# A change to a kernel

A Trainium2 kernel in raw Bass. Each change is traced through the code before it is run; then its result is given, and at the end why.

## The inputs

From the reference program:

~~~python
kernel_name = 'mk_flamingo_gated_d1_seqx_r4_c8a348'
~~~

The reference program's inputs, by name, type and shape:

~~~text
x: float32 [4, 512, 256]
ctx_1024: float32 [4, 512, 256]
g_xattn: float32 [1]
g_ffn: float32 [1]
L0_xattn_wq: float32 [1024, 256]
L0_xattn_wk: float32 [1024, 256]
L0_xattn_wv: float32 [1024, 256]
L0_xattn_wo: float32 [256, 1024]
L0_ffn_shared_up: float32 [2, 128, 256]
L0_ffn_shared_down: float32 [2, 256, 128]
L0_ffn_routed_up: float32 [16, 128, 256]
L0_ffn_routed_down: float32 [16, 256, 128]
L0_ffn_router_w: float32 [16, 256]
~~~

## The kernel

This version passes the check below. Parts that the changes do not touch are left out, as marked.

~~~python
from contextlib import ExitStack
import numpy as np
from concourse import mybir
F32 = mybir.dt.float32
F32R = mybir.dt.float32r
ALU = mybir.AluOpType
ACT = mybir.ActivationFunctionType
AX_X = mybir.AxisListType.X
P = 128
B, L, D = 4, 512, 256
H, DH, W = 16, 64, 64
QUAD = 32
ROPE_BASE = 10000.0
KC = D // P
TT = L // P
G = 4
GD = G * DH
GROUPS = H // G
UNITS = B * GROUPS
CHUNKS = UNITS * G
NS, NR, TOPK = 2, 16, 4
NE = NS + NR
SENT = 8 - TOPK
EPS = 1e-5
SCALE = float(DH) ** -0.5
MASKED = -1e30
PIECE = KC * D
WPIECES = 4 * GROUPS
RAW = 4
WARM_UP = 3
EARLY = 7
def products(stationary, moving):
    (sh, sl), (mh, ml) = stationary, moving
    return ((sh, mh), (sh, ml), (sl, mh))
def build(nc, x_d, ctx_d, gx_d, gf_d, w_d, e_d, rw_d, cos_d, sin_d, mask_d, ident_d, out_d):
    with ExitStack() as ctx:
        def sb(name, shape, dt=F32):
            return ctx.enter_context(nc.sbuf_tensor(name, shape, dt))
        def sem(name):
            return ctx.enter_context(nc.semaphore(name))
        x = sb("x", [P, B, TT, D])
# ... lines 42 to 47 left out
        cos = sb("cos", [P, L])
        sin = sb("sin", [P, L])
        mask = sb("mask", [P, 2, P])
        ident = sb("ident", [P, P])
        xn = sb("xn", [P, TT, D])
        stats = sb("stats", [P, TT, 6])
        mv = sb("mv", [P, TT, 2])
        vare = sb("vare", [P, TT])
        rstd = sb("rstd", [P, TT])
        mhalf = sb("mhalf", [P, TT])
        gates_in = sb("gates_in", [P, 2])
        tg = sb("tg", [P, 2])
        rw = sb("rw", [P, KC, NR])
        rw_parts = sb("rw_parts", [P, KC, 2, NR], F32R)
        sizes = dict(swap=(2, 2, L), qT=(2, 2, L), kT=(2, 2, W + L), spare=(1, 2, 896),
                     v_al=(2, TT, GD), v_sh=(2, TT, GD))
        arena = sb("arena", [P, sum(int(np.prod(s)) for s in sizes.values())])
        cuts, at = {}, 0
        for name, (a, b, c) in sizes.items():
            cuts[name] = arena[:, at:at + a * b * c].rearrange("p (a b c) -> p a b c", a=a, b=b)
            at += a * b * c
        idle = cuts["spare"][:, 0, 0, 0:L]
        swap = cuts["swap"]
        qT, kT = cuts["qT"], cuts["kT"]
        v_al, v_sh = cuts["v_al"], cuts["v_sh"]
        gate_bc = arena[:, 0:NR * L].rearrange("p (e n) -> p e n", e=NR)
        sneg = sb("sneg", [P, 2, TT, P])
        prob = sb("prob", [P, 3, TT, P])
        pT = sb("pT", [P, 4, TT, P])
        nmax = sb("nmax", [P, 4, TT])
        rsum = sb("rsum", [P, 4, TT])
        rinv = sb("rinv", [P, 2, TT])
        oTh = sb("oTh", [P, 2, L], F32R)
        oTl = sb("oTl", [P, 2, L], F32R)
        act_g = sneg[:, :, :, :].rearrange("p a t c -> p a (t c)")
        act_f = prob[:, :, :, :].rearrange("p a t c -> p a (t c)")
        lmax = sb("lmax", [P, TT])
        lex = sb("lex", [P, TT, NR])
        lexp = sb("lexp", [P, TT, NR])
        lsum = sb("lsum", [P, TT])
        linv = sb("linv", [P, TT])
        pr = sb("pr", [P, TT, NR + SENT])
        top = sb("top", [P, TT, 8])
        rep = sb("rep", [P, TT, NR + SENT])
        gate = sb("gate", [P, TT, NR])
        gT = craw[0:NR, 0, :]
        gT_d = nc.dram_tensor("gate_scratch", (B, NR, L), F32).ap()
        ring = [ctx.enter_context(nc.psum_tensor(f"ring{i}", [P, 2, L], F32)) for i in range(2)]
        psS = [ctx.enter_context(nc.psum_tensor(f"psS{i}", [P, TT, P], F32)) for i in range(2)]
        psT = ctx.enter_context(nc.psum_tensor("psT", [P, TT, P], F32))
        psO = ctx.enter_context(nc.psum_tensor("psO", [P, L], F32))
# ... lines 99 to 116 left out
        qk_swap = [sem("q_swap"), sem("k_swap")]
        qk_mul = [sem("q_mul"), sem("k_mul")]
        qk_rot = [sem("q_rot"), sem("k_rot")]
        v_pe, v_out = sem("v_pe"), sem("v_out")
        v_in = [sem(f"v_in{i}") for i in range(2)]
        s_pe, s_max, s_exp = sem("s_pe"), sem("s_max"), sem("s_exp")
        s_inv, s_norm = sem("s_inv"), sem("s_norm")
        p_pe, p_out = sem("p_pe"), sem("p_out")
# ... lines 125 to 133 left out
        def slot(i):
            return i if i < NE else i - NE
        def expert_piece(e):
            return WPIECES + e
        prologue = [("ctx", 0), ("w", 0), ("stat", 0), ("w", 1), ("norm", 0), ("w", 2), ("k", 0),
                    ("v", 0), ("xT", 0), ("warm", 2), ("w", 3), ("w", 4), ("q", 0), ("w", 5), ("w", 6),
                    ("k", 1), ("warm", 3)]
        steps = []
        for c in range(CHUNKS + 4):
            u, k = divmod(c, 4)
            b, g = divmod(u, GROUPS)
            jobs = []
            if k == 0 and u + 1 < UNITS:
                jobs.append(("q", u + 1))
            if k == 1 and 1 <= u and u + 1 < UNITS:
                jobs.append(("k", u + 1))
            if (u, k) == (0, 1) or (k == 2 and 1 <= u and u + 1 < UNITS):
                jobs.append(("v", u + 1))
            if k == 2 and g == 2 and b + 1 < B:
                jobs.append(("xT", b + 1))
            if k == 3 and u >= 1:
                jobs.append(("y", u - 1))
            if k == 3 and g == 2 and b + 1 < B:
                jobs.append(("ctx", b + 1))
            if (u, k) == (0, 1):
                jobs.append(("w", EARLY))
            if u == 0 and k in (3,):
                jobs.append(("warm", 1))
            if u < 2 and k >= 2:
                jobs += [("w", 8 + 4 * u + 2 * (k - 2)), ("w", 9 + 4 * u + 2 * (k - 2))]
            if k == 3 and g == 1 and b + 1 < B:
                jobs.append(("stat", b + 1))
            if k == 0 and g == 2 and b + 1 < B:
                jobs.append(("norm", b + 1))
            jobs += {(UNITS - 3, 1): [("stat", B)], (UNITS - 3, 3): [("norm", B)],
                     (UNITS - 2, 3): [("xT", B)], (UNITS - 1, 0): [("r", 0)],
                     (UNITS - 1, 1): [("pick", 0)],
                     (UNITS - 1, 2): [("gT", 0)]}.get((u, k), [])
            if (u, k) == (UNITS - 4, 0):
                jobs += [("w", expert_piece(e)) for e in range(NS)]
            if UNITS - 2 <= u < UNITS:
                jobs.append(("w", expert_piece(NS + 4 * (u - (UNITS - 2)) + k)))
            if u == UNITS:
                jobs.append(("spread", k))
            if u == UNITS and 1 <= k <= NS:
                jobs.append(("expert", k - 1))
            steps.append((c, jobs))
        attended = {2 * p + 4: p for p in range(CHUNKS // 2)}
        experts = [(b, e) for b in range(B) for e in range(NE)]
        N = len(experts)
        after = {n: [] for n in range(N + 2)}
        for e in range(NS + 8, NE):
            after[e - 8].append(("w", expert_piece(e)))
        for b in range(B - 1):
            for e, kind in ((5, "stat"), (6, "norm"), (8, "xT"), (10, "r"), (12, "pick"), (14, "gT")):
                after[b * NE + e].append((kind, b + 1 + (B if kind in ("stat", "norm", "xT") else 0)))
            after[b * NE + 14] += [("spread", 4 * (b + 1) + quarter) for quarter in range(4)]
        for b in range(B):
            after[b * NE + NE + 1].append(("z", b))
        in_ring = ("xT", "q", "k", "v", "y", "r", "gT")
        jobs_a = [j for jobs in [prologue] + [jobs for _, jobs in steps] for j in jobs]
        ring_jobs = [j for j in jobs_a if j[0] in in_ring and j != ("xT", 0)]
        ring_at = {j: n - len(ring_jobs) % 2 for n, j in enumerate(ring_jobs)}
        def banks(job):
            if job in ring_at:
                r = ring[ring_at[job] % 2]
                return [r[:, 0, :], r[:, 1, :]]
            return [psT[:, :, :].rearrange("p t c -> p (t c)"),
                    psO[:, :]]
        def both_banks(job):
            return ring[ring_at[job] % 2]
        def rotated(u, pair=1):
            return pair + 1 if u == 0 else u + 2
        def rotations(u):
            if u == 0:
                return [(rotated(0, pair), slice(pair, pair + 1)) for pair in range(2)]
            return [(rotated(u), slice(0, 2))]
        def released(job):
            kind, n = job
            return {"xT": (xT_lo, n + 1), "q": (qk_mul[0], rotated(n)), "k": (qk_mul[1], rotated(n)),
                    "v": (v_out, n + 1), "y": (y_out, n + 1),
                    "r": (r_sub, n + 1), "gT": (gT_out, n + 1)}[kind]
        def fillings(u):
            return u // 2 + 1
        def side(j):
            return 0 if j < B else (j - B) % 2
        def wait_w_lo(eng, i):
            if i < EARLY:
                eng.wait_ge(w_lo_v, i + 1)
            else:
                eng.wait_ge(w_lo_p, i - EARLY + 1)
        def wait_slot_free(eng, i):
            if i >= NE:
                g, m = divmod(slot(i), 4)
                eng.wait_ge(y_pe if m == 3 else v_pe, (B - 1) * GROUPS + g + 1)
        def gated_parts(n):
            if n < NS:
                return xTh[1][:, n, :], xTl[1][:, n, :]
            return oTh[:, n % 2, :], oTl[:, n % 2, :]
        def sums(b, half):
            if b % 2:
                return ring[1][:, half, :]
            return psS[half][:, :, :].rearrange("p t c -> p (t c)")
# ... lines 237 to 239 left out
        def _(sp):
            def load_piece(i):
                if i >= RAW:
                    sp.wait_ge(w_hi, i - RAW + 1)
                    wait_w_lo(sp, i - RAW)
                src = w_d[i] if i < WPIECES else e_d[i - WPIECES]
                sp.dma_start(raw[:, i % RAW, :], src).then_inc(in_raw[i % RAW], 16)
            def load_ctx(b):
                if b:
                    sp.wait_ge(c_lo, b)
                sp.dma_start(craw[:, :, :], ctx_d[b]).then_inc(in_ctx, 16)
            def shift_values(u):
                sp.wait_ge(v_out, u + 1)
                sp.dma_start(v_sh[W:P, u % 2, :, :], v_al[0:W, u % 2, :, :]).then_inc(v_in[u % 2], 16)
                sp.dma_start(v_sh[0:W, u % 2, 1:TT, :],
                             v_al[W:P, u % 2, 0:TT - 1, :]).then_inc(v_in[u % 2], 16)
            def spread_gates(n):
                b, quarter = divmod(n, 4)
                if quarter == 0:
                    sp.wait_ge(gT_out, b + 1)
                    sp.dma_start(gT_d[b], gT).then_inc(gT_dram, 16)
                    sp.wait_ge(gT_dram, 16 * (b + 1))
                for r in range(quarter * NR // 4, (quarter + 1) * NR // 4):
                    if b:
                        sp.wait_ge(f_mul, (b - 1) * NR + r + 1)
                    elif r == 0:
                        sp.wait_ge(s_pe, CHUNKS)
                    sp.dma_start(gate_bc[:, r, :],
                                 gT_d[b, r].partition_broadcast(P)).then_inc(gate_in[r], 16)
            load_ctx(0)
            load_piece(0)
            sp.dma_start(x[:, 0, :, :], x_d[0]).then_inc(in_x[0], 16)
            sp.dma_start(ident[:, :], ident_d).then_inc(in_ident, 16)
            load_piece(1)
            load_piece(2)
            sp.dma_start(cos[:, :], cos_d).then_inc(in_rope, 16)
            sp.dma_start(sin[:, :], sin_d).then_inc(in_rope, 16)
            load_piece(3)
            for dst, src in ((mask[:, :, :], mask_d), (rw[:, :, :], rw_d),
                             (gates_in[:, 0:1], gx_d.partition_broadcast(P)),
                             (gates_in[:, 1:2], gf_d.partition_broadcast(P))):
                sp.dma_start(dst, src).then_inc(in_const, 16)
            def store(b):
                for half in range(2):
                    sp.wait_ge(z_out, 2 * b + half + 1)
                    sp.dma_start(out_d[b][:, 2 * half:2 * half + 2, :],
                                 x[:, b, 2 * half:2 * half + 2, :]).then_inc(out_done, 16)
            def do(job):
                kind, n = job
                if kind == "w" and n + RAW < WPIECES + NE:
                    load_piece(n + RAW)
                elif kind == "q" and n % GROUPS == 0 and n // GROUPS + 1 < B:
                    b = n // GROUPS + 1
                    sp.dma_start(x[:, b, :, :], x_d[b]).then_inc(in_x[b], 16)
                    load_ctx(b)
                elif kind == "v":
                    shift_values(n)
                elif kind == "spread":
                    spread_gates(n)
                elif kind == "z":
                    store(n)
            for job in jobs_a + [j for n in range(NS, N + 2) for j in after[n]]:
                do(job)
            sp.wait_ge(out_done, 16 * 2 * B)
        @block.gpsimd
        def _(pool):
            links = [0]
            def link(ins):
                links[0] += 1
                ins.then_inc(pool_link, 1)
                pool.wait_ge(pool_link, links[0])
            pool.memset(idle[:, :], 0.0).then_inc(idle_set, 1)
            pool.memset(kT[:, :, :, 0:W], 0.0)
            pool.memset(v_sh[0:W, :, 0, :], 0.0)
            pool.memset(pr[:, :, NR:], -1.0)
            pool.memset(mhalf[:, :], -0.5).then_inc(pool_init, 1)
            pool.wait_ge(pool_init, 1)
            def do(job):
                kind, n = job
                if kind == "w" and n >= EARLY:
                    pool.wait_ge(w_hi, n + 1)
                    pool.tensor_tensor(wl[:, slot(n), :], raw[:, n % RAW, :],
                                       wh[:, slot(n), :].bitcast(F32),
                                       ALU.subtract).then_inc(w_lo_p, 1)
                elif kind == "ctx" and n:
                    pool.wait_ge(c_hi, n + 1)
                    pool.tensor_tensor(xTl[1][:, :, :], craw[:, :, :], xTh[1][:, :, :].bitcast(F32),
                                       ALU.subtract).then_inc(c_lo, 1)
                elif kind in "qk":
                    i = "qk".index(kind)
                    dst = qT[:, n % 2, :, :] if kind == "q" else kT[:, n % 2, :, W:]
                    if n == 0:
                        pool.wait_ge(in_rope, 32)
                    for done, pairs in rotations(n):
                        part = swap[:, i, pairs, :]
                        pool.wait_ge(qk_swap[i], done)
                        link(pool.tensor_tensor(part, part,
                                                sin[:, :].unsqueeze(1).to_broadcast(part.shape),
                                                ALU.mult))
                        pool.wait_ge(qk_mul[i], done)
                        pool.tensor_tensor(dst[:, pairs, :], dst[:, pairs, :], part,
                                           ALU.add).then_inc(qk_rot[i], 1)
                elif kind == "stat":
                    pool.wait_ge(ln_stat, n + 1)
                    link(pool.tensor_scalar(vare[:, :], mv[:, :, 1], EPS, None, ALU.add))
                    pool.tensor_tensor(rstd[:, :], vare[:, :], mhalf[:, :],
                                       ALU.pow).then_inc(ln_rstd, 1)
            for job in jobs_a + [j for n in range(NS, N + 2) for j in after[n]]:
                do(job)
        @block.scalar
        def _(act):
            def round_bank_pair(dst, job, ready, done):
                act.wait_ge(ready, job[1] + 1)
                two = banks(job)
                if job in ring_at:
                    act.activation(dst[:, :, :], both_banks(job)[:, :, :], ACT.Copy).then_inc(done, 1)
                else:
                    act.activation(dst[:, 0, :], two[0], ACT.Copy)
                    act.activation(dst[:, 1, :], two[1], ACT.Copy).then_inc(done, 1)
            def gelu(n):
                act.wait_ge(up_pe, n + 1)
                if n >= 2:
                    act.wait_ge(f_lo, n - 1)
                act.activation(act_g[:, n % 2, :], ring[0][:, n % 2, :],
                               ACT.Gelu).then_inc(f_gelu, 1)
            def round_gated(n):
                b, e = experts[n]
                if e < NS:
                    act.wait_ge(f_gelu, n + 1)
                else:
                    act.wait_ge(f_mul, b * NR + e - NS + 1)
                if n < NS:
                    act.wait_ge(v_pe, UNITS)
                elif n < NS + 2:
                    act.wait_ge(y_pe, UNITS)
                else:
                    act.wait_ge(down_pe, 2 * (n - 1))
                src = act_g if e < NS else act_f
                act.activation(gated_parts(n)[0], src[:, n % 2, :], ACT.Copy).then_inc(f_hi, 1)
            def expert(n):
                if n < N:
                    gelu(n)
                if 1 <= n <= N:
                    round_gated(n - 1)
            def do(job):
                kind, n = job
                if kind == "w":
                    act.wait_ge(in_raw[n % RAW], 16 * (n // RAW + 1))
                    wait_slot_free(act, n)
                    act.activation(wh[:, slot(n), :], raw[:, n % RAW, :], ACT.Copy).then_inc(w_hi, 1)
                elif kind == "ctx":
                    act.wait_ge(in_ctx, 16 * (n + 1))
                    if n:
                        act.wait_ge(v_pe, GROUPS * n)
                    act.activation(xTh[1][:, :, :], craw[:, :, :], ACT.Copy).then_inc(c_hi, 1)
                elif kind == "xT":
                    round_bank_pair(xTh[side(n)], job, xT_pe, xT_hi)
                elif kind == "v":
                    act.wait_ge(v_pe, n + 1)
                    if n >= 2:
                        act.wait_ge(oT_pe, 2 * (n - 1))
                        act.wait_ge(v_in[n % 2], 32 * (fillings(n) - 1))
                    act.activation(v_al[:, n % 2, :, :].rearrange("p t d -> p (t d)"),
                                   both_banks(job)[:, :, :].rearrange("p a n -> p (a n)"),
                                   ACT.Copy).then_inc(v_out, 1)
                elif kind == "expert":
                    expert(n)
                elif kind == "r":
                    act.wait_ge(r_sub, n + 1)
                    act.activation(lexp[:, :, :], lex[:, :, :], ACT.Exp).then_inc(r_exp, 1)
            def softmax_numerator(c):
                act.wait_ge(s_max, c + 1)
                if c >= 3:
                    act.wait_ge(p_pe, c - 2)
                for t in range(TT):
                    last = act.activation(prob[:, c % 3, t, :], sneg[:, c % 2, t, :], ACT.Exp,
                                          bias=nmax[:, c % 4, t:t + 1], scale=-1.0,
                                          accum_out=rsum[:, c % 4, t:t + 1])
                last.then_inc(s_exp, 1)
            def copy_transposed(c):
                act.wait_ge(p_pe, c + 1)
                if c >= 4:
                    act.wait_ge(oT_pe, c // 2 - 1)
                act.activation(pT[:, c % 4, :, :], psT[:, :, :], ACT.Copy).then_inc(p_out, 1)
            def round_att(p):
                act.wait_ge(oT_pe, p + 1)
                if p >= 2:
                    act.wait_ge(y_pe, p // 2)
                act.activation(oTh[:, p % 2, :], psO[:, :], ACT.Copy).then_inc(oT_hi, 1)
            for job in prologue:
                do(job)
            act.wait_ge(in_const, consts)
            act.activation(tg[:, :], gates_in[:, :], ACT.Tanh).then_inc(tg_done, 1)
            act.activation(rw_parts[:, :, 0, :], rw[:, :, :], ACT.Copy).then_inc(rw_hi, 1)
            for c, jobs in steps:
                if 2 <= c <= CHUNKS + 1:
                    copy_transposed(c - 2)
                if c in attended:
                    round_att(attended[c])
                if c < CHUNKS:
                    softmax_numerator(c)
                for job in jobs:
                    do(job)
            for n in range(NS, N + 2):
                expert(n)
                for job in after[n]:
                    do(job)
        @block.vector
        def _(dve):
            links = [0]
            def link(ins):
                links[0] += 1
                ins.then_inc(dve_link, 1)
                dve.wait_ge(dve_link, links[0])
            def rest_bank_pair(dst, hi, job, hi_done, done):
                dve.wait_ge(hi_done, job[1] + 1)
                two = banks(job)
                if job in ring_at:
                    dve.tensor_tensor(dst[:, :, :], both_banks(job)[:, :, :], hi[:, :, :].bitcast(F32),
                                      ALU.subtract).then_inc(done, 1)
                else:
                    dve.tensor_tensor(dst[:, 0, :], two[0], hi[:, 0, :].bitcast(F32), ALU.subtract)
                    dve.tensor_tensor(dst[:, 1, :], two[1], hi[:, 1, :].bitcast(F32),
                                      ALU.subtract).then_inc(done, 1)
            def statistics(j):
                b = j % B
                if j < B:
                    dve.wait_ge(in_x[b], 16)
                else:
                    dve.wait_ge(y_out, GROUPS * (b + 1))
                for t in range(TT):
                    last = dve.bn_stats(stats[:, t, :], x[:, b, t, :])
                link(last)
                for t in range(TT):
                    last = dve.bn_aggr(mv[:, t, :], stats[:, t, :])
                last.then_inc(ln_stat, 1)
            def normalise(j):
                dve.wait_ge(ln_rstd, j + 1)
                if j:
                    dve.wait_ge(xT_pe, j)
                for t in range(TT):
                    last = dve.tensor_scalar(xn[:, t, :], x[:, j % B, t, :], mv[:, t, 0:1],
                                             rstd[:, t:t + 1], ALU.subtract, ALU.mult)
                last.then_inc(ln_norm, 1)
            def rotate(job):
# ... lines 485 to 489 left out
                else:
                    dve.wait_ge(qk_rot[i], rotated(u - 1))
                if u >= 2:
                    dve.wait_ge(s_pe, G * (u - 1))
                dst = qT[:, u % 2, :, :] if kind == "q" else kT[:, u % 2, :, W:]
                for _, pairs in rotations(u):
                    part = both_banks(job)[:, pairs, :]
                    dve.stream_shuffle(swap[:, i, pairs, :], part,
                                       [(lane + QUAD // 2) % QUAD for lane in range(QUAD)]
                                       ).then_inc(qk_swap[i], 1)
                    dve.tensor_tensor(dst[:, pairs, :], part,
                                      cos[:, :].unsqueeze(1).to_broadcast(part.shape),
                                      ALU.mult).then_inc(qk_mul[i], 1)
            def router(b):
                job = ("r", b)
                by_parts = banks(job)[0][:, 0:2 * TT * NR].rearrange("p (t a e) -> p t a e", t=TT, a=2)
                dve.wait_ge(r_pe, b + 1)
                link(dve.tensor_copy(lex[:, :, :], by_parts[:, :, 0, :]))
                link(dve.tensor_tensor(lex[:, :, :], lex[:, :, :], by_parts[:, :, 1, :], ALU.add))
                link(dve.tensor_reduce(lmax[:, :], lex[:, :, :], AX_X, ALU.max))
                dve.tensor_tensor(lex[:, :, :], lex[:, :, :],
                                  lmax[:, :].unsqueeze(2).to_broadcast([P, TT, NR]),
                                  ALU.subtract).then_inc(r_sub, 1)
            def pick(b):
# ... lines 514 to 529 left out
                dve.scalar_tensor_tensor(gate[:, :, :], rep[:, :, 0:NR], -1.5, pr[:, :, 0:NR],
                                         ALU.is_lt, ALU.mult).then_inc(r_gate, 1)
            def gated(n):
                b, e = experts[n]
                r = e - NS
                dve.wait_ge(f_gelu, n + 1)
                dve.wait_ge(gate_in[r], 16 * (b + 1))
                if b == 0 and r == 0:
                    dve.wait_ge(p_pe, CHUNKS)
                dve.wait_ge(f_hi, n - 1)
                dve.tensor_tensor(act_f[:, n % 2, :], act_g[:, n % 2, :], gate_bc[:, r, :],
                                  ALU.mult).then_inc(f_mul, 1)
            def rest_gated(n):
                b, e = experts[n]
                dve.wait_ge(f_hi, n + 1)
                hi, lo = gated_parts(n)
                src = act_g if e < NS else act_f
                dve.tensor_tensor(lo, src[:, n % 2, :], hi.bitcast(F32),
                                  ALU.subtract).then_inc(f_lo, 1)
            def expert(n):
                if n < N and experts[n][1] >= NS:
                    gated(n)
                if 1 <= n <= N:
                    rest_gated(n - 1)
            def do(job):
                kind, n = job
                if kind == "w" and n < EARLY:
                    dve.wait_ge(w_hi, n + 1)
                    dve.tensor_tensor(wl[:, slot(n), :], raw[:, n % RAW, :],
                                      wh[:, slot(n), :].bitcast(F32), ALU.subtract
                                      ).then_inc(w_lo_v, 1)
                elif kind == "ctx" and n == 0:
                    dve.wait_ge(c_hi, 1)
                    dve.tensor_tensor(xTl[1][:, :, :], craw[:, :, :], xTh[1][:, :, :].bitcast(F32),
                                      ALU.subtract).then_inc(c_lo, 1)
                elif kind == "stat":
                    statistics(n)
                elif kind == "norm":
                    normalise(n)
                elif kind == "xT":
                    rest_bank_pair(xTl[side(n)], xTh[side(n)], job, xT_hi, xT_lo)
                elif kind in "qk":
                    rotate(job)
                elif kind == "y":
                    b = n // GROUPS
                    dve.wait_ge(y_pe, n + 1)
                    if n:
                        dve.wait_ge(y_out, n)
                    else:
                        dve.wait_ge(tg_done, 1)
                    dve.scalar_tensor_tensor(x[:, b, :, :].rearrange("p t d -> p (t d)"),
                                             both_banks(job)[:, :, :].rearrange("p a n -> p (a n)"),
                                             tg[:, 0:1], x[:, b, :, :].rearrange("p t d -> p (t d)"),
                                             ALU.mult, ALU.add).then_inc(y_out, 1)
                elif kind == "r":
                    router(n)
                elif kind == "pick":
                    pick(n)
                elif kind == "gT":
                    dve.wait_ge(gT_pe, n + 1)
                    if n:
                        dve.wait_ge(gT_dram, 16 * n)
                    dve.tensor_copy(gT, banks(job)[0][0:NR, :]).then_inc(gT_out, 1)
                elif kind == "expert":
                    expert(n)
                elif kind == "z":
                    for half in range(2):
                        dve.wait_ge(down_pe, 2 * NE * (n + 1) - 1 + half)
                        tokens = x[:, n, 2 * half:2 * half + 2, :].rearrange("p t d -> p (t d)")
                        dve.scalar_tensor_tensor(tokens, sums(n, half), tg[:, 1:2], tokens,
                                                 ALU.mult, ALU.add).then_inc(z_out, 1)
            def score_max(c):
                dve.wait_ge(s_pe, c + 1)
                if c == 0:
                    dve.wait_ge(in_const, consts)
                if c >= 2:
                    dve.wait_ge(s_exp, c - 1)
                for t in range(TT):
                    last = dve.tensor_tensor_reduce(sneg[:, c % 2, t, :], psS[c % 2][:, t, :],
                                                    mask[:, min(t, 1), :], -SCALE, -MASKED * 1e3,
                                                    ALU.add, ALU.min, nmax[:, c % 4, t:t + 1])
                last.then_inc(s_max, 1)
            def divide(c):
                dve.wait_ge(s_exp, c + 1)
                if c:
                    dve.wait_ge(s_norm, c)
                dve.reciprocal(rinv[:, c % 2, :], rsum[:, c % 4, :]).then_inc(s_inv, 1)
                dve.wait_ge(s_inv, c + 1)
                dve.tensor_tensor(prob[:, c % 3, :, :], prob[:, c % 3, :, :],
                                  rinv[:, c % 2, :].unsqueeze(2).to_broadcast([P, TT, P]),
                                  ALU.mult).then_inc(s_norm, 1)
            def rest_att(p):
                dve.wait_ge(oT_hi, p + 1)
                dve.tensor_tensor(oTl[:, p % 2, :], psO[:, :], oTh[:, p % 2, :].bitcast(F32),
                                  ALU.subtract).then_inc(oT_lo, 1)
            for job in prologue:
                do(job)
            dve.wait_ge(rw_hi, 1)
            dve.tensor_tensor(rw_parts[:, :, 1, :], rw[:, :, :],
                              rw_parts[:, :, 0, :].bitcast(F32), ALU.subtract).then_inc(rw_lo, 1)
            for c, jobs in steps:
                if c < CHUNKS and c % 2 == 0:
                    score_max(c)
                    score_max(c + 1)
                if 1 <= c <= CHUNKS:
                    divide(c - 1)
                if c in attended:
                    rest_att(attended[c])
                for job in jobs:
                    do(job)
            for n in range(NS, N + 2):
                expert(n)
                for job in after[n]:
                    do(job)
        @block.tensor
        def _(pe):
            def product(out, stationary, moving, start=True, stop=True, check=False):
                n = len(stationary)
                for i, (s, m) in enumerate(zip(stationary, moving)):
                    for j, (a, b) in enumerate(products(s, m)):
                        last = pe.matmul(out, a, b, start=start and i == 0 and j == 0,
                                         stop=stop and i == n - 1 and j == 2,
                                         skip_group_check=check)
                return last
            def weights(i):
                pe.wait_ge(w_hi, i + 1)
                wait_w_lo(pe, i)
            def cols(i, a, n):
                return wh[:, slot(i), a:a + n], wl[:, slot(i), a:a + n]
            def keep_warm(count, in_prologue=True):
                bank = psS[0][:, :, :].rearrange("p t c -> p (t c)") if in_prologue else psO[:, :]
                for _ in range(count):
                    pe.matmul(bank, idle[:, 0:P], idle[:, :],
                              start=True, stop=True)
            def claim(job):
# ... lines 665 to 668 left out
                elif job[0] == "xT" and job[1]:
                    pe.wait_ge(p_out, CHUNKS)
                    pe.wait_ge(oT_lo, CHUNKS // 2)
                    if job[1] > B + 1:
                        pe.wait_ge(gT_out, job[1] - B)
# ... lines 674 to 677 left out
            def up(n):
# ... lines 679 to 688 left out
                X = side(B + b)
# ... lines 690 to 692 left out
            def down(n):
# ... lines 694 to 696 left out
                if e == 0:
# ... lines 698 to 701 left out
                    else:
                        pe.wait_ge(s_max, CHUNKS)
                hi, lo = gated_parts(n)
                for t in range(TT):
# ... lines 706 to 710 left out
                    if t % 2:
                        last.then_inc(down_pe, 1)
            def expert(n):
                if n < N:
                    up(n)
                if n >= 2:
                    down(n - 2)
            def do(job):
# ... lines 719 to 736 left out
                elif kind in "qk":
# ... lines 738 to 744 left out
                    X = 0 if kind == "q" else 1
                    for half in range(2):
                        last = product(two[half], [cols(i, kc * D + half * P, P) for kc in range(KC)],
                                       [(xTh[X][:, kc, :], xTl[X][:, kc, :]) for kc in range(KC)])
                    last.then_inc(qk_pe["qk".index(kind)], 1)
                elif kind == "v":
                    b, g = divmod(n, GROUPS)
# ... lines 752 to 770 left out
                elif kind == "r":
                    pe.wait_ge(rw_lo, 1)
                    pe.wait_ge(xT_lo, B + n + 1)
                    X = side(B + n)
# ... lines 775 to 788 left out
            def scores(c):
                u, h = divmod(c, G)
                if h == 0:
                    pe.wait_ge(qk_rot[0], rotated(u, 0))
                    pe.wait_ge(qk_rot[1], rotated(u, 0))
                if h == 2 and u == 0:
                    pe.wait_ge(qk_rot[0], rotated(u))
                    pe.wait_ge(qk_rot[1], rotated(u))
                if c:
                    pe.wait_ge(s_max, c)
                for blk in range(L // W):
                    t, e = divmod(blk, 2)
                    for odd in range(2):
                        rows = slice(odd * DH, odd * DH + DH)
                        last = pe.matmul(psS[odd][e * W:(e + 1) * W, t, :],
                                         qT[rows, u % 2, h // 2, blk * W:(blk + 1) * W],
                                         kT[rows, u % 2, h // 2, blk * W:(blk + 2) * W],
                                         start=True, stop=True)
                        if blk == L // W - 1:
                            last.then_inc(s_pe, 1)
            def transpose_probs(c):
                pe.wait_ge(s_norm, c + 1)
                if c:
                    pe.wait_ge(p_out, c)
                for t in range(TT):
                    last = pe.transpose(psT[:, t, :], prob[:, c % 3, t, :], ident[:, :])
                last.then_inc(p_pe, 1)
            def values(p):
                u, pair = divmod(p, 2)
                pe.wait_ge(p_out, 2 * p + 2)
                if pair == 0:
                    pe.wait_ge(v_out, u + 1)
                    pe.wait_ge(v_in[u % 2], 32 * fillings(u))
                if p:
                    pe.wait_ge(oT_lo, p)
                else:
                    pe.wait_ge(pool_init, 1)
                for blk in range(L // W):
                    t, e = divmod(blk, 2)
                    v = v_al if e else v_sh
                    for h in range(2):
                        head = 2 * pair + h
                        last = pe.matmul(psO[h * DH:(h + 1) * DH, blk * W:(blk + 1) * W],
                                         v[:, u % 2, t, head * DH:(head + 1) * DH],
                                         pT[:, (2 * p + h) % 4, t, e * W:(e + 1) * W],
                                         start=True, stop=True)
                last.then_inc(oT_pe, 1)
            pe.wait_ge(idle_set, 1)
            keep_warm(WARM_UP)
            for job in prologue:
                do(job)
            for c, jobs in steps:
                if c < CHUNKS and c % 2 == 0:
                    scores(c)
                if c in attended:
                    values(attended[c])
                if 2 <= c <= CHUNKS + 1:
                    transpose_probs(c - 2)
                for job in jobs:
                    do(job)
            for n in range(NS, N + 2):
                expert(n)
                for job in after[n]:
                    do(job)
_OUT = ((B, L, D), "float32")
def tables():
    freqs = (1.0 / np.float32(ROPE_BASE) ** (np.arange(0, DH, 2, dtype=np.float32) / np.float32(DH)))
    ang = np.arange(L, dtype=np.float32)[:, None] * freqs.astype(np.float32)[None, :]
    row = np.arange(P)
    ang = ang[:, row % DH // QUAD * (QUAD // 2) + row % (QUAD // 2)].T
    cos = np.ascontiguousarray(np.cos(ang).astype(np.float32))
    sin = np.sin(ang).astype(np.float32) * np.where(row % QUAD < QUAD // 2, -1, 1).astype(np.float32)[:, None]
    r = np.arange(P)[:, None] % W
    c = np.arange(P)[None, :]
    seen = np.where(c < W, c >= r, c - W <= r)
    first = seen & ~((np.arange(P)[:, None] < W) & (c < W))
    mask = np.stack([np.where(m, 0.0, MASKED) for m in (first, seen)], 1).astype(np.float32)
    return cos, np.ascontiguousarray(sin), mask, np.eye(P, dtype=np.float32)
def kernel(x, ctx_1024, g_xattn, g_ffn, L0_xattn_wq, L0_xattn_wk, L0_xattn_wv, L0_xattn_wo,
           L0_ffn_shared_up, L0_ffn_shared_down, L0_ffn_routed_up, L0_ffn_routed_down,
# ... lines 869 to 871 left out
    def a(v):
        return np.asarray(v)
# ... lines 874 to 886 left out
    cos, sin, mask, ident = tables()
# ... lines 888 to 891 left out
    args = [nc.dram_tensor(k, v.shape, F32, kind="ExternalInput").ap() for k, v in arrays.items()]
    args.append(nc.dram_tensor("out", (B, P, TT, D), F32, kind="ExternalOutput").ap())
# ... lines 894 to 897 left out
~~~

## The check

Each version is built for the chip and then run in the instruction-level simulator with its race detector on. The run must end, and the outputs must be finite and agree with the reference within bounds. A version can fail by a data race, a semaphore race, a deadlock, NaN or inf, wrong values, a read of memory that it has not written, or a refusal by the build. The simulator fills memory that was never written with NaN and refuses most reads of bytes that still belong to an earlier tile.

## Change 1, to the kernel above

~~~diff
--- before.py
+++ after.py
@@ -29,6 +29,8 @@
 RAW = 4
 WARM_UP = 3
 EARLY = 7
+LAG = 3
+BUFS = 4
 def products(stationary, moving):
     (sh, sl), (mh, ml) = stationary, moving
     return ((sh, mh), (sh, ml), (sl, mh))
@@ -59,27 +61,28 @@
         tg = sb("tg", [P, 2])
         rw = sb("rw", [P, KC, NR])
         rw_parts = sb("rw_parts", [P, KC, 2, NR], F32R)
-        sizes = dict(swap=(2, 2, L), qT=(2, 2, L), kT=(2, 2, W + L), spare=(1, 2, 896),
+        sizes = dict(swap=(2, 2, L), qT=(2, 2, L), kT=(2, 2, W + L), idle=(1, 1, L), late=(2, TT, P), spare=(1, 1, 256),
                      v_al=(2, TT, GD), v_sh=(2, TT, GD))
         arena = sb("arena", [P, sum(int(np.prod(s)) for s in sizes.values())])
         cuts, at = {}, 0
         for name, (a, b, c) in sizes.items():
             cuts[name] = arena[:, at:at + a * b * c].rearrange("p (a b c) -> p a b c", a=a, b=b)
             at += a * b * c
-        idle = cuts["spare"][:, 0, 0, 0:L]
+        idle = cuts["idle"][:, 0, 0, :]
         swap = cuts["swap"]
         qT, kT = cuts["qT"], cuts["kT"]
         v_al, v_sh = cuts["v_al"], cuts["v_sh"]
         gate_bc = arena[:, 0:NR * L].rearrange("p (e n) -> p e n", e=NR)
-        sneg = sb("sneg", [P, 2, TT, P])
-        prob = sb("prob", [P, 3, TT, P])
+        sneg_a = sb("sneg", [P, 2, TT, P])
+        sneg = [sneg_a[:, 0, :, :], sneg_a[:, 1, :, :], cuts["late"][:, 0, :, :], cuts["late"][:, 1, :, :]]
+        prob = sb("prob", [P, BUFS, TT, P])
         pT = sb("pT", [P, 4, TT, P])
         nmax = sb("nmax", [P, 4, TT])
         rsum = sb("rsum", [P, 4, TT])
-        rinv = sb("rinv", [P, 2, TT])
+        rinv = sb("rinv", [P, BUFS, TT])
         oTh = sb("oTh", [P, 2, L], F32R)
         oTl = sb("oTl", [P, 2, L], F32R)
-        act_g = sneg[:, :, :, :].rearrange("p a t c -> p a (t c)")
+        act_g = sneg_a[:, :, :, :].rearrange("p a t c -> p a (t c)")
         act_f = prob[:, :, :, :].rearrange("p a t c -> p a (t c)")
         lmax = sb("lmax", [P, TT])
         lex = sb("lex", [P, TT, NR])
@@ -147,12 +150,14 @@
                 jobs.append(("q", u + 1))
             if k == 1 and 1 <= u and u + 1 < UNITS:
                 jobs.append(("k", u + 1))
-            if (u, k) == (0, 1) or (k == 2 and 1 <= u and u + 1 < UNITS):
+            if k == 3 and u + 1 < UNITS:
                 jobs.append(("v", u + 1))
             if k == 2 and g == 2 and b + 1 < B:
                 jobs.append(("xT", b + 1))
-            if k == 3 and u >= 1:
-                jobs.append(("y", u - 1))
+            if k == 2 and 2 <= u < UNITS:
+                jobs.append(("y", u - 2))
+            if (u, k) == (UNITS, 0):
+                jobs.append(("y", UNITS - 2))
             if k == 3 and g == 2 and b + 1 < B:
                 jobs.append(("ctx", b + 1))
             if (u, k) == (0, 1):
@@ -178,9 +183,10 @@
             if u == UNITS and 1 <= k <= NS:
                 jobs.append(("expert", k - 1))
             steps.append((c, jobs))
-        attended = {2 * p + 4: p for p in range(CHUNKS // 2)}
+        attended = {2 * p + LAG + 2: p for p in range(CHUNKS // 2)}
         experts = [(b, e) for b in range(B) for e in range(NE)]
         N = len(experts)
+        FIRST = NS + 1
         after = {n: [] for n in range(N + 2)}
         for e in range(NS + 8, NE):
             after[e - 8].append(("w", expert_piece(e)))
@@ -190,6 +196,9 @@
             after[b * NE + 14] += [("spread", 4 * (b + 1) + quarter) for quarter in range(4)]
         for b in range(B):
             after[b * NE + NE + 1].append(("z", b))
+        for n in range(NS, FIRST):
+            steps[-1][1].extend([("expert", n)] + after[n])
+        steps[-1][1].append(("y", UNITS - 1))
         in_ring = ("xT", "q", "k", "v", "y", "r", "gT")
         jobs_a = [j for jobs in [prologue] + [jobs for _, jobs in steps] for j in jobs]
         ring_jobs = [j for j in jobs_a if j[0] in in_ring and j != ("xT", 0)]
@@ -264,6 +273,7 @@
                         sp.wait_ge(f_mul, (b - 1) * NR + r + 1)
                     elif r == 0:
                         sp.wait_ge(s_pe, CHUNKS)
+                        sp.wait_ge(s_exp, CHUNKS)
                     sp.dma_start(gate_bc[:, r, :],
                                  gT_d[b, r].partition_broadcast(P)).then_inc(gate_in[r], 16)
             load_ctx(0)
@@ -298,7 +308,7 @@
                     spread_gates(n)
                 elif kind == "z":
                     store(n)
-            for job in jobs_a + [j for n in range(NS, N + 2) for j in after[n]]:
+            for job in jobs_a + [j for n in range(FIRST, N + 2) for j in after[n]]:
                 do(job)
             sp.wait_ge(out_done, 16 * 2 * B)
         @block.gpsimd
@@ -314,6 +324,24 @@
             pool.memset(pr[:, :, NR:], -1.0)
             pool.memset(mhalf[:, :], -0.5).then_inc(pool_init, 1)
             pool.wait_ge(pool_init, 1)
+            def turn(i, n):
+                for done, pairs in rotations(n):
+                    part = swap[:, i, pairs, :]
+                    pool.wait_ge(qk_swap[i], done)
+                    link(pool.tensor_tensor(part, part,
+                                            sin[:, :].unsqueeze(1).to_broadcast(part.shape),
+                                            ALU.mult))
+            def join(i, n):
+                dst = (qT[:, n % 2, :, :], kT[:, n % 2, :, W:])[i]
+                for done, pairs in rotations(n):
+                    pool.wait_ge(qk_mul[i], done)
+                    pool.tensor_tensor(dst[:, pairs, :], dst[:, pairs, :], swap[:, i, pairs, :],
+                                       ALU.add).then_inc(qk_rot[i], 1)
+            def divide(c):
+                pool.wait_ge(s_inv, c + 1)
+                pool.tensor_tensor(prob[:, c % BUFS, :, :], prob[:, c % BUFS, :, :],
+                                   rinv[:, c % BUFS, :].unsqueeze(2).to_broadcast([P, TT, P]),
+                                   ALU.mult).then_inc(s_norm, 1)
             def do(job):
                 kind, n = job
                 if kind == "w" and n >= EARLY:
@@ -325,13 +353,13 @@
                     pool.wait_ge(c_hi, n + 1)
                     pool.tensor_tensor(xTl[1][:, :, :], craw[:, :, :], xTh[1][:, :, :].bitcast(F32),
                                        ALU.subtract).then_inc(c_lo, 1)
-                elif kind in "qk":
+                elif kind in "qk" and n < 1 + (kind == "k"):
                     i = "qk".index(kind)
-                    dst = qT[:, n % 2, :, :] if kind == "q" else kT[:, n % 2, :, W:]
                     if n == 0:
                         pool.wait_ge(in_rope, 32)
                     for done, pairs in rotations(n):
                         part = swap[:, i, pairs, :]
+                        dst = (qT[:, n % 2, :, :], kT[:, n % 2, :, W:])[i]
                         pool.wait_ge(qk_swap[i], done)
                         link(pool.tensor_tensor(part, part,
                                                 sin[:, :].unsqueeze(1).to_broadcast(part.shape),
@@ -344,8 +372,25 @@
                     link(pool.tensor_scalar(vare[:, :], mv[:, :, 1], EPS, None, ALU.add))
                     pool.tensor_tensor(rstd[:, :], vare[:, :], mhalf[:, :],
                                        ALU.pow).then_inc(ln_rstd, 1)
-            for job in jobs_a + [j for n in range(NS, N + 2) for j in after[n]]:
+            for job in prologue:
                 do(job)
+            for c, jobs in steps:
+                u, k = divmod(c, G)
+                if u + 1 < UNITS:
+                    if k == 1:
+                        turn(0, u + 1)
+                        join(0, u + 1)
+                    if k == 2 and u:
+                        turn(1, u + 1)
+                    if k == 3 and u:
+                        join(1, u + 1)
+                if 1 <= c <= CHUNKS:
+                    divide(c - 1)
+                for job in jobs:
+                    do(job)
+            for n in range(FIRST, N + 2):
+                for job in after[n]:
+                    do(job)
         @block.scalar
         def _(act):
             def round_bank_pair(dst, job, ready, done):
@@ -409,10 +454,10 @@
                     act.activation(lexp[:, :, :], lex[:, :, :], ACT.Exp).then_inc(r_exp, 1)
             def softmax_numerator(c):
                 act.wait_ge(s_max, c + 1)
-                if c >= 3:
-                    act.wait_ge(p_pe, c - 2)
+                if c >= BUFS:
+                    act.wait_ge(p_pe, c - BUFS + 1)
                 for t in range(TT):
-                    last = act.activation(prob[:, c % 3, t, :], sneg[:, c % 2, t, :], ACT.Exp,
+                    last = act.activation(prob[:, c % BUFS, t, :], sneg[c % BUFS][:, t, :], ACT.Exp,
                                           bias=nmax[:, c % 4, t:t + 1], scale=-1.0,
                                           accum_out=rsum[:, c % 4, t:t + 1])
                 last.then_inc(s_exp, 1)
@@ -432,15 +477,15 @@
             act.activation(tg[:, :], gates_in[:, :], ACT.Tanh).then_inc(tg_done, 1)
             act.activation(rw_parts[:, :, 0, :], rw[:, :, :], ACT.Copy).then_inc(rw_hi, 1)
             for c, jobs in steps:
-                if 2 <= c <= CHUNKS + 1:
-                    copy_transposed(c - 2)
+                if LAG <= c < CHUNKS + LAG:
+                    copy_transposed(c - LAG)
                 if c in attended:
                     round_att(attended[c])
                 if c < CHUNKS:
                     softmax_numerator(c)
                 for job in jobs:
                     do(job)
-            for n in range(NS, N + 2):
+            for n in range(FIRST, N + 2):
                 expert(n)
                 for job in after[n]:
                     do(job)
@@ -602,22 +647,18 @@
                 dve.wait_ge(s_pe, c + 1)
                 if c == 0:
                     dve.wait_ge(in_const, consts)
-                if c >= 2:
-                    dve.wait_ge(s_exp, c - 1)
+                if c >= BUFS:
+                    dve.wait_ge(s_exp, c - BUFS + 1)
                 for t in range(TT):
-                    last = dve.tensor_tensor_reduce(sneg[:, c % 2, t, :], psS[c % 2][:, t, :],
+                    last = dve.tensor_tensor_reduce(sneg[c % BUFS][:, t, :], psS[c % 2][:, t, :],
                                                     mask[:, min(t, 1), :], -SCALE, -MASKED * 1e3,
                                                     ALU.add, ALU.min, nmax[:, c % 4, t:t + 1])
                 last.then_inc(s_max, 1)
-            def divide(c):
+            def invert(c):
                 dve.wait_ge(s_exp, c + 1)
-                if c:
-                    dve.wait_ge(s_norm, c)
-                dve.reciprocal(rinv[:, c % 2, :], rsum[:, c % 4, :]).then_inc(s_inv, 1)
-                dve.wait_ge(s_inv, c + 1)
-                dve.tensor_tensor(prob[:, c % 3, :, :], prob[:, c % 3, :, :],
-                                  rinv[:, c % 2, :].unsqueeze(2).to_broadcast([P, TT, P]),
-                                  ALU.mult).then_inc(s_norm, 1)
+                if c >= BUFS:
+                    dve.wait_ge(s_norm, c - BUFS + 1)
+                dve.reciprocal(rinv[:, c % BUFS, :], rsum[:, c % BUFS, :]).then_inc(s_inv, 1)
             def rest_att(p):
                 dve.wait_ge(oT_hi, p + 1)
                 dve.tensor_tensor(oTl[:, p % 2, :], psO[:, :], oTh[:, p % 2, :].bitcast(F32),
@@ -632,12 +673,12 @@
                     score_max(c)
                     score_max(c + 1)
                 if 1 <= c <= CHUNKS:
-                    divide(c - 1)
+                    invert(c - 1)
                 if c in attended:
                     rest_att(attended[c])
                 for job in jobs:
                     do(job)
-            for n in range(NS, N + 2):
+            for n in range(FIRST, N + 2):
                 expert(n)
                 for job in after[n]:
                     do(job)
@@ -811,7 +852,7 @@
                 if c:
                     pe.wait_ge(p_out, c)
                 for t in range(TT):
-                    last = pe.transpose(psT[:, t, :], prob[:, c % 3, t, :], ident[:, :])
+                    last = pe.transpose(psT[:, t, :], prob[:, c % BUFS, t, :], ident[:, :])
                 last.then_inc(p_pe, 1)
             def values(p):
                 u, pair = divmod(p, 2)
@@ -842,11 +883,11 @@
                     scores(c)
                 if c in attended:
                     values(attended[c])
-                if 2 <= c <= CHUNKS + 1:
-                    transpose_probs(c - 2)
+                if LAG <= c < CHUNKS + LAG:
+                    transpose_probs(c - LAG)
                 for job in jobs:
                     do(job)
-            for n in range(NS, N + 2):
+            for n in range(FIRST, N + 2):
                 expert(n)
                 for job in after[n]:
                     do(job)
~~~

### Trace

1. The diff, in order.
- Constants: LAG=3, BUFS=4.
- Arena: `spare` (1792 floats) becomes `idle` (512), `late` (1024), `spare` (256).
- `sneg` becomes four slots, two of them in `late`. `prob` goes from 3 to 4 slots and `rinv` from 2 to 4. `act_g` stays on `sneg_a`.
- Job list: `v` always at k=3; `y(u-2)` at k=2 for 2<=u<UNITS; y(14) at (16,0); y(15) at the end.
- `attended` becomes {2p+5: p}; FIRST=3, with expert 2 put in the last step.
- SP: one added wait, `s_exp` CHUNKS.
- Pool: `turn`, `join`, and `divide` moved from DVE, with its own step loop.
- ACT: prob/sneg indices modulo 4, wait `p_pe` c-3, copies at LAG.
- DVE: `score_max` waits `s_exp` c-3; `invert` replaces `divide`.
- PE: prob index modulo 4, transposes at LAG.

2. Arena layout. swap 2048 + qT 2048 + kT 2304 + idle 512 + late 1024 + spare 256 = 8192 floats, the same end as before (6400 + 1792). `gate_bc` spans exactly NR*L = 8192 and so covers `late`. Spread 0 overwrites it after `s_pe` 64 and the new `s_exp` 64, which covers ACT's last reads of sneg slots 2 and 3. `v_al` and `v_sh` keep their place. The SBUF growth is 2 KiB for `prob` plus 32 bytes for `rinv`. Lines 42 to 47 hide some allocations, so no total can be formed.

3. Slot reuse in the softmax.
- Chunk 4 writes sneg slot 0 and nmax slot 0 after `s_exp` >= 1, which is ACT's read of chunk 0.
- ACT writes prob slot 0 and rsum slot 0 for c=4 after `p_pe` >= 1. That transpose waited for `s_norm` 1, which waited for `s_inv` 1, so the reciprocal has read rsum slot 0.
- `invert(4)` writes rinv slot 0 after `s_norm` >= 1.
- Last trip: c=63 uses slot 3 after `p_pe` 60. All are closed.

4. Is Pool's `divide` legal and ordered? Its operands are SBUF only, so the ban on GpSimd in PSUM is not touched. It waits for `s_inv` c+1, and DVE waited for `s_exp` c+1 before that, so prob and rinv are complete. Each core handles its own 16 partitions and nothing crosses partitions. `s_norm` has one incrementing engine. Closed.

5. Pool rotation. `do` handles q(0), k(0), k(1). The loop handles q(1) at step 1, and then q(u+1) at k=1, k(u+1) turned at k=2 and joined at k=3. For k(2): turn at step 6, join at step 7. `link` in `turn` waits for the product before `join` reads swap. DVE's k(3) rotation at step 9 waits for `qk_rot[1]` >= rotated(2) = 4, reached by k(0) twice, k(1), k(2). No gap here, though lines 485 to 489 of `rotate` are left out.

6. Copies and values. values(p) at step 2p+5 needs `p_out` 2p+2; ACT's copy of chunk 2p+1 is at step 2p+4. values(0) is at step 5 and values(31) at step 67, the last step. copy(4) at step 7 waits for `oT_pe` >= 1, from step 5. ACT's v(2) at step 7 waits for `oT_pe` >= 2; values(1) is at PE's step 7, before that step's jobs. Consistent.

7. The move of `y` is next. `round_att(p)` contains `act.wait_ge(y_pe, p // 2)` for p >= 2. round_att(2) sits at step 9 and needs `y_pe` >= 1. y(0) is issued for u=2, k=2, which is step 10. Can PE reach y(0) at step 10 while ACT is stopped in step 9?

8. State with ACT stopped in round_att(2):
- ACT has done copy(6), so `p_out` = 7, and softmax up to chunk 8, so `s_exp` = 9.
- DVE step 8 did score_max(8) and (9), `s_max` = 10, invert(7), and its jobs q(3) and norm(1). In step 9 it does invert(8), then `rest_att(2)`, which waits for `oT_hi` >= 3. ACT has given only 2. DVE stops there, before its step 9 jobs, one of which is the rotation of k(3).
- PE step 9: values(2) waits for `oT_lo` >= 2, met; transpose(6); product k(3). Step 10: scores(10) needs `s_max` >= 10, met. transpose(7) needs `s_norm` 8 (Pool's divide(7) at step 8) and `p_out` 7, both met. Then come the jobs.

9. Order of the jobs at step 10. For u=2, g=2, k=2, b=0 the code appends `("xT", 1)` and then `("y", 0)`. The ring sequence is q(3), k(3), xT(1), y(0), v(3). `ring_at` numbers them consecutively, so q(3) and xT(1) share a ring, and k(3) and y(0) share the other. xT(1) needs q(3) consumed, which DVE did at step 8. y(0) needs k(3)'s two banks to be free; `released` gives for k(3) `qk_mul[1]` >= rotated(3) = 5. DVE has raised it to 4 only, by k(0) twice, k(1), k(2). The fifth comes from the rotation that stands behind `rest_att(2)`.

10. The cycle: PE's y(0) waits for DVE's rotation of k(3); that stands behind rest_att(2), which waits for ACT's round_att(2); that waits for `y_pe` 1 from y(0). Lines 665 to 668 of `claim` are left out, so the wait itself is not printed. `released(job)` exists to supply exactly that wait. Without it PE would overwrite banks that DVE has still to read. The printed ring assignment leaves no way to a correct run.

11. Does another unit avoid it? At u=3, k=2 (step 14) there is no xT: the sequence is v(3), q(4), k(4), y(1), and y(1) shares with q(4), rotated at step 12 before the blocked step 13. So the circular wait arises only at g=2 with xT, first at step 10. The old order had y(u-1) at k=3 and its first round_att at step 8, where y(0) was already issued at step 7, so it never formed there.

12. Later places, briefly. ctx(1) at step 11 needs `v_pe` 4; v(3) is placed before it in the same job list. Expert 2 and y(15) come long after step 10 and cannot be first. Steps 3 to 6 show no earlier race.

13. Weighing: the fault at step 10 does not depend on timing, since each engine's queue is in order and all four waits are fixed. A race would come first only if the unseen `claim` did not use `released`, which is unlikely. The forecast is a hang with ACT, DVE and PE stopped around y(0).

Verdict before the run: it deadlocks (chance of passing: 4 in 100).

### Result

The version deadlocked.

~~~text
DeadlockException: Deadlock detected!
simulate(): machine quiescent with 8 timeline(s) still parked — deadlock:
  Core 0: DVE waits for ACT, ACT waits for PE, PE waits for DVE.
  Core 0: DVE is stuck at I-2209 (TensorTensor, kernel.py:664): oT_hi (Sem148) is 2 and must be >= 3. ACT I-878 (Activation, kernel.py:473) would add 1, but ACT is stuck at it; 29 more instructions would add to it.
  Core 0: ACT is stuck at I-878 (Activation, kernel.py:473): y_pe (Sem150) is 0 and must be >= 1. PE I-4070 (Matmult, kernel.py:691) would add 1, but comes 25 instructions after I-4045, where PE is stuck; 15 more instructions would add to it.
  Core 0: PE is stuck at I-4045 (EventSemaphore, just before kernel.py:691): k_mul (Sem133) is 4 and must be >= 5. DVE I-2214 (TensorTensor, kernel.py:545) would add 1, but comes 3 instructions after I-2209, where DVE is stuck; 12 more instructions would add to it.
  Core 0: PL is stuck at I-455 (TensorTensor, kernel.py:331): k_swap (Sem131) is 4 and must be >= 5. DVE I-2213 (StreamShuffle, kernel.py:542) would add 1, but comes 2 instructions after I-2209, where DVE is stuck; 12 more instructions would add to it.
  Core 0: SP is stuck at I-126 (DMACopy, kernel.py:262): v_out (Sem137) is 3 and must be >= 4. ACT I-911 (Activation, kernel.py:447) would add 1, but comes 24 instructions after I-878, where ACT is stuck; 12 more instructions would add to it.
~~~

## Trying a fix

Step 10 found it: `k_mul` 4 of 5 stops PE at y(0), `y_pe` 0 of 1 stops ACT, `oT_hi` 2 of 3 stops DVE. The new `y` line follows `xT`. Putting it first pairs each such y with the q job two before, already rotated, and keeps k=2.

~~~diff
--- before.py
+++ after.py
@@ -153,8 +153,8 @@
             if k == 3 and u + 1 < UNITS:
                 jobs.append(("v", u + 1))
+            if k == 2 and 2 <= u < UNITS:
+                jobs.append(("y", u - 2))
             if k == 2 and g == 2 and b + 1 < B:
                 jobs.append(("xT", b + 1))
-            if k == 2 and 2 <= u < UNITS:
-                jobs.append(("y", u - 2))
             if (u, k) == (UNITS, 0):
                 jobs.append(("y", UNITS - 2))
~~~

y(0) now claims q(3)'s ring, released at DVE step 8; xT(1) takes k(3)'s. The same order holds at u=6 and u=10. At u=15, y(13) shares with xT(4), consumed at step 59. The ring count stays 70, so ring parity at the end is unchanged. The remaining risk is in the left-out waits of `up` and `down`, because expert 2 now precedes y(15). That risk is smaller than the evidence for completion. Chance of passing: 83 in 100.

The patched version passed the check.

The run confirms that the reordered jobs end and pass in the simulator; the patched version was not run on a chip. The patch cures the fault and keeps `y(u-2)` at k=2. It gives up some freedom: xT(1) now waits for k(3)'s banks, whose rotation stands behind `rest_att(2)`, where it had waited for q(3)'s. The pass also removes the forecast's doubt about the left-out waits of `up` and `down`.

## Why change 1 failed

The rule comes from the code: engines take their steps in order, so a job on whose count another engine waits must not need banks that are freed only behind that wait. Before the change y(0) stood in step 7, sharing with k(2), rotated in step 5, ahead of round_att(2) in step 8.

A chip would hang too: the Trainium skill lists an unsatisfiable set of semaphore waits as a cause of hangs.

The trace in hindsight. The forecast of the trace was right. Steps 7 to 10 decided it, and their waits agree with the message.

Step 2 is false in "Spread 0 overwrites it", where it speaks of `late`. `late` takes floats 6912 to 7935 of the arena, which lie in rows 13 to 15 of `gate_bc`. Spread 0 writes only rows 0 to 3, and spread 3 writes rows 12 to 15. SP issues spread 3 behind the same two waits, so the conclusion stands.

Step 13 is false in "all four waits are fixed": the cycle holds three waits, `oT_hi`, `y_pe` and `k_mul`. Pool's wait on `k_swap` is a consequence and lies outside it.

Step 10 rested on the left-out lines of `claim` and inferred the wait from `released`. The message confirms it, with PE parked on `k_mul` >= 5, and so settles the doubt in step 13 about a race instead.

Step 11 is false in "its first round_att at step 8": in the old order round_att(0) is in step 4, and step 8 holds round_att(2), the first that waits for `y_pe`. Its conclusion, that the circular wait needs xT ahead of y, stands, and the patched version bears it out: with only those two jobs exchanged it passes.

To carry over. When a change moves jobs that share a PSUM ring, or moves a wait for such a job, list for each job which earlier job now holds its banks. Check that the release of those banks does not stand, on any engine, behind a wait that needs the job itself.
